# A change to a kernel

A Trainium2 kernel in raw Bass. Each change is traced through the code before it is run; then its result is given, and at the end why.

## The inputs

The reference program's inputs, by name, type and shape:

~~~text
L0_attn_x: float32 [1, 1024, 256]
L0_attn_Wq: float32 [16, 256, 16]
L0_attn_bq: float32 [16, 16]
L0_attn_Wk: float32 [16, 256, 16]
L0_attn_bk: float32 [16, 16]
L0_attn_Wv: float32 [16, 256, 16]
L0_attn_bv: float32 [16, 16]
L0_attn_Wo: float32 [256, 256]
L0_attn_bo: float32 [256]
L0_ffn_router_w: float32 [32, 256]
L0_ffn_router_b: float32 [32]
L0_ffn_gate_w: float32 [32, 192, 256]
L0_ffn_up_w: float32 [32, 192, 256]
L0_ffn_down_w: float32 [32, 256, 192]
L0_ffn_shared_gate_w: float32 [192, 256]
L0_ffn_shared_up_w: float32 [192, 256]
L0_ffn_shared_down_w: float32 [256, 192]
L1_attn_wq: float32 [256, 256]
L1_attn_wk: float32 [256, 256]
L1_attn_wv: float32 [256, 256]
L1_attn_wo: float32 [256, 256]
L1_ffn_w_norm: float32 [256]
L1_ffn_w_router: float32 [256, 32]
L1_ffn_w_gate: float32 [32, 256, 176]
L1_ffn_w_up: float32 [32, 256, 176]
L1_ffn_w_down: float32 [32, 176, 256]
L1_ffn_sw_gate: float32 [256, 704]
L1_ffn_sw_up: float32 [256, 704]
L1_ffn_sw_down: float32 [704, 256]
L1_ffn_w_shared_gate: float32 [256, 1]
~~~

## The kernel

This version passes the check below. Parts that the changes do not touch are left out, as marked.

~~~python
import numpy as np
import concourse.bass as bass
from concourse import mybir
from contextlib import ExitStack
F32 = mybir.dt.float32
BF16 = mybir.dt.bfloat16
I32 = mybir.dt.int32
U32 = mybir.dt.uint32
ALU = mybir.AluOpType
ACT = mybir.ActivationFunctionType
AX = mybir.AxisListType
P = 128
T = 1024
NT = T // P
D = 256
KD = D // P
H = 16
DH = D // H
HG = 4
NG = H // HG
CH = 512
NC = T // CH
TPC = CH // P
E = 32
K = 4
SCALE = DH ** -0.5
LN_EPS = 1e-5
RMS_EPS = 1e-6
BIG = 1.0e30
SKIP = float(1 << 20)
CAP = 128
PARTS = 3
Q_PARTS = ((0, 3, 0), (3, 3, 1), (6, 1, 2))
K_PARTS = ((0, 3), (3, 3), (6, 1))
NPROD = 7
KQ = NPROD * DH
NSH = 2
KX = KQ + NSH
ONES_AT = KQ // 32 * 32
INTER = (192, 176)
CHUNK = (96, 88)
SHARED = (192, 704)
TILES = (64, 32)
E0 = (0, TILES[0])
R0 = (0, TILES[0] // 4)
NR = (E, E + 1)
RING = 4
SLOTS_AT = D
GATES_AT = D + K
TOKEN_AT = D + 2 * K
W = TOKEN_AT + 1
def exp_steps():
    return [(c, b) for c in range(NC) for b in range(TPC * (c + 1))]
STEPS = exp_steps()
NSTEP = len(STEPS)
def max_units():
    units = []
    for i in range(NT):
        if i >= TPC:
            units += [(0, i, hh, 1, 0, CH) for hh in range(HG)]
        w = (i % TPC + 1) * P
        n = {1: 4, 2: 2, 3: 1, 4: 1}[w // P]
        units += [(1, i, hh, n, (i // TPC) * CH, w) for hh in range(0, HG, n)]
    return units
MAX_UNITS = max_units()
NMAX = len(MAX_UNITS)
RB = 3
PB = 3
# ... lines 69 to 89 left out
SCHEDULE = schedule()
UNITS = [x for x in SCHEDULE if x[0] in ("max", "rows", "turn")]
UNIT_NO = {x: n for n, x in enumerate(UNITS)}
EMPTIED = [sum(y[0] != "rows" for y in UNITS[:n + 1]) for n in range(len(UNITS))]
ROWS_DONE = [sum(y[0] == "rows" for y in UNITS[:n + 1]) for n in range(len(UNITS))]
DIAGONAL = [b >= TPC * c for c, b in STEPS]
def masked_steps(st):
    g, s = divmod(st, NSTEP)
    return g * sum(DIAGONAL) + sum(DIAGONAL[:s + 1])
class Chain:
    def __init__(self, eng, sem):
        self.eng, self.sem, self.n = eng, sem, 0
    def step(self, ins):
        self.n += 1
        ins.then_inc(self.sem, 1)
    def wait(self):
        self.eng.wait_ge(self.sem, self.n)
    def link(self, ins):
        self.step(ins)
        self.wait()
def build(nc, a, out):
    ctx = ExitStack()
    with ctx:
        sems = {}
        def S(name):
            if name not in sems:
                sems[name] = ctx.enter_context(nc.semaphore(name))
            return sems[name]
        def sb(name, shape, dt=F32):
            return ctx.enter_context(nc.sbuf_tensor(name, shape, dt))
        qk_parts = [nc.dram_tensor(f"qk_parts{L}", (2, PARTS, DH, H, T), BF16).ap() for L in range(2)]
        slot_rows = [nc.dram_tensor(f"slot_rows{L}", (TILES[L] * P, W), F32).ap() for L in range(2)]
        acc = [[nc.dram_tensor(f"acc{L}_{x}", (T + P, D), F32).ap() for x in range(2)] for L in range(2)]
# ... lines 123 to 129 left out
        before = sb("before", [P, P], BF16)
# ... lines 131 to 140 left out
        bias_v = sb("bias_v", [P, D])
        bias_o = sb("bias_o", [P, D])
        cos_t = sb("cos_t", [P, T])
        sin_t = sb("sin_t", [P, T])
        V = sb("V", [P, NT, H, 32])
        w_sgu = sb("w_sgu", [P, KD, 2 * SHARED[1]])
        w_sdn = sb("w_sdn", [P, 8, D])
        w_rt = sb("w_rt", [P, KD, E + 1])
        b_rt = sb("b_rt", [P, E])
        w_nm = sb("w_nm", [P, D])
        QA = sb("QA", [P, H, T], BF16)
        KA = sb("KA", [P, H, T], BF16)
        X = sb("X", [P, 10240])
# ... lines 154 to 165 left out
        KAf = KA[:, :, :].rearrange("p h t -> p (h t)").bitcast(F32)
        rows = X[:, 0:RING * W].rearrange("p (r n) -> p r n", r=RING)
        rowsT = X[:, 1088:1600].rearrange("p (r k n) -> p r k n", r=2, k=KD)
        eact = X[:, 1600:2112].rearrange("p (r n) -> p r n", r=2)
        esilu = X[:, 2112:2624].rearrange("p (r n) -> p r n", r=2)
        erows = X[:, 2624:3136].rearrange("p (r n) -> p r n", r=2)
        ssilu = X[:, 3072:4096].rearrange("p (r n) -> p r n", r=2)
        shout = X[:, 4096:6144].rearrange("p (t n) -> p t n", t=NT)
        sum_odd = X[:, 6144:8192].rearrange("p (t n) -> p t n", t=NT)
        onehot = X[:, 8192:9216].rearrange("p (t k e) -> p t k e", t=NT, k=K)
        prod = X[:, 9216:10240].rearrange("p (t k e) -> p t k e", t=NT, k=K)
        w_gu = KAf[:, 0:RING * 2 * KD * INTER[0]].rearrange("p (r n) -> p r n", r=RING)
        w_dn = KAf[:, RING * 768:RING * 768 + RING * 2 * D].rearrange("p (r n) -> p r n", r=RING)
        empty = sb("empty", [P, W])
        own_first = sb("own_first", [P, RING])
        pause = sb("pause", [P, RING])
        own = sb("own", [P, RING])
        mine = sb("mine", [P, RING, K])
        egate = sb("egate", [P, RING])
# ... lines 185 to 194 left out
        gate = sb("gate", [P, NT, K])
# ... lines 196 to 209 left out
        ps = ctx.enter_context(nc.psum_tensor("ps", [P, 8, CH], F32))
        block = ctx.enter_context(nc.Block())
        @block.sync
        def _(sp):
# ... lines 214 to 217 left out
            def attention_weights(L):
                sp.dma_start(w_qkv[:, :, :, :], a[f"qkv{L}"].rearrange("a (k p) n -> p a k n", p=P))\
                  .then_inc(S(f"w_qkv{L}"), 16)
            def output_weights(L):
                sp.dma_start(w_o[:, :, :], a[f"wo{L}"].rearrange("(k p) n -> p k n", p=P)).then_inc(S(f"w_o{L}"), 16)
            def row_of(dst, name, sem):
                n = dst.shape[1]
                sp.dma_start(dst[:, :], a[name].rearrange("(o n) -> o n", o=1).broadcast_to([P, n])).then_inc(sem, 16)
            def expert_constants(L):
                n = 2 * SHARED[L]
                sp.dma_start(w_rt[:, :, 0:NR[L]], a[f"router{L}"].rearrange("(k p) n -> p k n", p=P))\
                  .then_inc(S(f"w_router{L}"), 16)
                sp.dma_start(w_sgu[:, :, 0:n], a[f"sgu{L}"]).then_inc(S(f"w_shared{L}"), 16)
                sp.dma_start(w_sdn[0:CHUNK[L], 0:SHARED[L] // CHUNK[L], :],
                             a[f"sdn{L}"].rearrange("(c p) n -> p c n", p=CHUNK[L])).then_inc(S(f"w_shared{L}"), 16)
            def empty_slots(L, i):
                sp.dma_start(slot_rows[L][i * P:(i + 8) * P, :].rearrange("(t p) d -> p t d", p=P),
                             empty[:, :].rearrange("p (o d) -> p o d", o=1).broadcast_to([P, 8, W]))\
                  .then_inc(S(f"slots_empty{L}"), 16)
            def zero_sums(L):
                sp.dma_start(acc[L][0][T:T + P, :], empty[:, 0:D]).then_inc(S(f"acc_start{L}"), 16)
                sp.dma_start(acc[L][1].rearrange("(t p) d -> p t d", p=P),
                             empty[:, 0:D].rearrange("p (o d) -> p o d", o=1).broadcast_to([P, NT + 1, D]))\
                  .then_inc(S(f"acc_start{L}"), 16)
# ... lines 242 to 244 left out
            for L in range(2):
# ... lines 246 to 248 left out
                for m in range(KD):
# ... lines 250 to 255 left out
                    if m == 0:
                        sp.wait_ge(S("consts" if L == 0 else "k_ones1"), 1)
                    for g in range(2 * m, 2 * m + 2):
                        hs = slice(HG * g, HG * (g + 1))
# ... lines 260 to 282 left out
                        for i in range(16 * g, 16 * g + 16, 8):
                            empty_slots(0, i)
                        empty_slots(1, 8 * g)
                if L == 0:
                    zero_sums(0)
                    zero_sums(1)
                ng, nd = KD * 2 * INTER[L], 2 * D
                def weights_in(r, e):
                    sp.dma_start(w_gu[:, r, 0:ng], a[f"gu{L}"][bass.ds(e, 1)].rearrange("o p n -> (o p) n"))\
                      .then_inc(S(f"w_gu_{r}"), 16)
                    sp.dma_start(w_dn[0:CHUNK[L], r, 0:nd], a[f"dn{L}"][bass.ds(e, 1)].rearrange("o p n -> (o p) n"))\
                      .then_inc(S(f"w_dn_{r}"), 16)
                def experts_of(i):
                    if L == 1:
                        return [i + r for r in range(RING)]
                    return [sp.value_load(texp_i[0:1, bass.ds(i + r, 1)], min_val=0, max_val=E - 1)
                            for r in range(RING)]
                sp.wait_ge(S(f"attn_proj{L}"), NT)
# ... lines 301 to 306 left out
                with sp.Fori(RING, TILES[L] - RING + 1, RING) as i0:
                    for r, e in enumerate(experts_of(i0)):
                        sp.wait_ge(S("e_down"), E0[L] + i0 + (r - RING + 1))
                        weights_in(r, e)
                for x in range(2):
                    sp.wait_ge(S(f"added_{x}"), 16 * (E0[L] + TILES[L]) // 2)
                for n in range(NC):
                    for x, dst in enumerate((shout, sum_odd)):
# ... lines 315 to 325 left out
        def _(pool):
# ... lines 327 to 358 left out
            for L in range(2):
# ... lines 360 to 386 left out
                def add_rows(blk, r):
                    i = blk * RING + r
                    pool.wait_ge(S("e_sb"), E0[L] + i + 1)
                    pool.tensor_tensor(pause[:, r:r + 1], empty[:, 0:1], empty[:, 1:2], ALU.add).then_inc(S("e_seen"), 1)
                    pool.wait_ge(S(f"acc_start{L}"), 16 * 3)
                    pool.indirect_dma_start(
                        out=acc[L][r % 2], out_offset=bass.IndirectOffsetOnAxis(ap=token[:, r:r + 1], axis=0),
                        in_=erows[:, r % 2, :], in_offset=None,
                        compute_op=ALU.add).then_inc(S(f"added_{r % 2}"), 16)
# ... lines 396 to 401 left out
        def _(pe):
            pe.wait_ge(S("consts"), 1)
            def transposes(tag, src, ready):
                for n in range(NC):
                    pe.wait_ge(*ready[n])
                    for k in range(KD):
                        for i in range(TPC):
                            mm = pe.transpose(ps[:, KD * n + k, i * P:(i + 1) * P],
                                              src[:, TPC * n + i, k * P:(k + 1) * P], identf[:, :])
                        mm.then_inc(S(f"xTp_{tag}"), 1)
            for L in range(2):
# ... lines 413 to 513 left out
                    if i >= 4:
                        pe.wait_ge(S(f"ao_sb{L}"), i - 3)
                    for k in range(KD):
                        mm = pe.matmul(ps[:, 4 + i % 4, 0:D], xT[:, k, i * P:(i + 1) * P], w_o[:, k, :],
                                       start=(k == 0), stop=(k == KD - 1))
                    mm.then_inc(S(f"attn_proj{L}"), 1)
                C = CHUNK[L]
                transposes(f"f{L}", xn, [(S(f"xn_f{L}"), TPC * (n + 1)) for n in range(NC)])
                pe.wait_ge(S(f"w_router{L}"), 16)
                pe.wait_ge(S(f"xT_f{L}"), KD * NC)
                pe.wait_ge(S(f"ao_sb{L}"), NT)
                for i in range(NT):
                    for k in range(KD):
                        mm = pe.matmul(ps[:, 4, i * NR[L]:(i + 1) * NR[L]], xT[:, k, i * P:(i + 1) * P],
                                       w_rt[:, k, 0:NR[L]], start=(k == 0), stop=(k == KD - 1))
                mm.then_inc(S(f"logits_ps{L}"), 1)
                pe.wait_ge(S(f"w_shared{L}"), 32)
                nsc = SHARED[L] // C
                def shared_up(u):
                    n, j = divmod(u, nsc)
                    if u >= 2:
                        pe.wait_ge(S(f"s_act{L}"), u - 1)
                    for x in range(2):
                        col = x * SHARED[L] + j * C
                        for k in range(KD):
                            mm = pe.matmul(ps[0:C, 2 * (u % 2) + x, :], w_sgu[:, k, col:col + C],
                                           xT[:, k, n * CH:(n + 1) * CH], start=(k == 0), stop=(k == KD - 1))
                    mm.then_inc(S(f"s_gu{L}"), 1)
                shared_up(0)
                shared_up(1)
                pe.wait_ge(S(f"picked{L}"), 1)
                for i in range(NT):
                    for j in range(i + 1):
                        mm = pe.matmul(ps[:, 5, i * E:(i + 1) * E], (ones if j < i else before)[:, :],
                                       picked[:, j, :], start=(j == 0), stop=(j == i))
                for j in range(NT):
# ... lines 550 to 552 left out
                for u in range(2, nsc * NC):
                    shared_up(u)
                actv = acts[:, 0:nsc * T].rearrange("p (c t) -> p c t", c=nsc)
                for i in range(NT):
                    pe.wait_ge(S(f"s_act{L}"), nsc * (i // TPC + 1))
                    if i >= 2:
                        pe.wait_ge(S(f"sh_sb{L}"), i - 1)
                    for j in range(nsc):
                        mm = pe.matmul(ps[:, 6 + i % 2, 0:D], actv[0:C, j, i * P:(i + 1) * P],
                                       w_sdn[0:C, j, :], start=(j == 0), stop=(j == nsc - 1))
                    mm.then_inc(S(f"sh_down{L}"), 1)
                I2 = INTER[L]
                def e_transpose(blk, r, first):
                    i = blk * RING + r
                    pe.wait_ge(S(f"rows_{r}"), 16 * (R0[L] + blk + 1))
                    if not (first and r < 2):
                        pe.wait_ge(S("rowsT"), E0[L] + i - 1)
                    for k in range(KD):
                        mm = pe.transpose(ps[:, r % 2, k * P:(k + 1) * P], rows[:, r, k * P:(k + 1) * P], identf[:, :])
                    mm.then_inc(S("e_tr"), 1)
                def e_up(blk, r, first):
                    i = blk * RING + r
                    pe.wait_ge(S("rowsT"), E0[L] + i + 1)
                    pe.wait_ge(S(f"w_gu_{r}"), 16 * (R0[L] + blk + 1))
                    if not (first and r < 2):
                        pe.wait_ge(S("e_act"), E0[L] + i - 1)
                    for x in range(2):
                        for j in range(2):
                            for k in range(KD):
                                col = (k * 2 + x) * I2 + j * C
                                mm = pe.matmul(ps[0:C, 2 + r % 2, (2 * x + j) * P:(2 * x + j + 1) * P],
                                               w_gu[:, r, col:col + C], rowsT[:, r % 2, k, :],
                                               start=(k == 0), stop=(k == KD - 1))
                    mm.then_inc(S("e_up"), 1)
                def e_down(blk, r, first):
                    i = blk * RING + r
                    pe.wait_ge(S("e_act"), E0[L] + i + 1)
                    pe.wait_ge(S(f"w_dn_{r}"), 16 * (R0[L] + blk + 1))
                    if not (first and r < 2):
                        pe.wait_ge(S("e_sb"), E0[L] + i - 1)
                    for j in range(2):
                        mm = pe.matmul(ps[:, 4 + r % 2, 0:D], eact[0:C, r % 2, j * P:(j + 1) * P],
                                       w_dn[0:C, r, j * D:(j + 1) * D], start=(j == 0), stop=(j == 1))
                    mm.then_inc(S("e_down"), 1)
                def e_block(blk, first, last):
                    for r in range(RING):
                        if not (last and r == RING - 1):
                            e_transpose(blk + (r + 1) // RING, (r + 1) % RING, first and r + 1 < RING)
                        e_up(blk, r, first)
                        if not (first and r == 0):
                            e_down(blk + (-1 if r == 0 else 0), (r - 1) % RING, first)
                pe.wait_ge(S(f"logits_sb{L}"), 1)
                pe.wait_ge(S(f"dest_done{L}"), 1)
                pe.wait_ge(S(f"s_act{L}"), nsc * NC)
                pe.wait_ge(S(f"sh_sb{L}"), NT)
                e_transpose(0, 0, True)
# ... lines 609 to 614 left out
        def _(act):
            for L in range(2):
                def xT_copy(tag):
                    for n in range(NC):
                        for k in range(KD):
                            u = KD * n + k
                            act.wait_ge(S(f"xTp_{tag}"), u + 1)
                            nc.scalar.activation(xT[:, k, n * CH:(n + 1) * CH], ps[:, u, :], ACT.Copy)\
                              .then_inc(S(f"xT_{tag}"), 1)
                xT_copy(f"a{L}")
                if L == 0:
                    act.wait_ge(S("bias_qkv"), 32)
                if L == 1:
                    act.wait_ge(S("summed0"), NC)
                for m in range(KD):
                    for j in range(2):
                        for n in range(NC):
                            u = (m * 2 + j) * NC + n
                            act.wait_ge(S(f"qk_ps{L}"), u + 1)
                            dst = qkf[:, j, m, n * CH:(n + 1) * CH]
                            if L == 0:
# ... lines 636 to 639 left out
                    for part in range(2):
                        for j in range(2):
                            n = 2 * m + j
                            if part == 0 and L == 0:
                                act.wait_ge(S(f"qk_sb{L}"), (n + 1) * NC)
                            if part == 0 and L == 1:
                                act.wait_ge(S("roped"), n + 1)
                            if part == 1:
                                act.wait_ge(S(f"parts_r1_{L}"), n + 1)
                            nc.scalar.activation(parts[:, j, m, part, :], qkf[:, j, m, :], ACT.Copy)\
                              .then_inc(S(f"parts_p{part + 1}_{L}"), 1)
                act.wait_ge(S(f"parts_out{L}"), 16 * 2 * KD * PARTS)
                def exps(st, p):
                    c, b = STEPS[st % NSTEP]
                    off = max(0, b * P - c * CH)
                    act.wait_ge(S(f"sc{L}"), 2 * st + p + 1)
                    if p == 0 and st >= PB:
                        act.wait_ge(S(f"pv{L}"), st - PB + 1)
                    nc.scalar.activation(probs[:, st % PB, 2 * p:2 * p + 2, off:CH], ps[:, 4 + 2 * p:6 + 2 * p, off:CH],
                                         ACT.Exp, scale=SCALE).then_inc(S(f"exp{L}"), 1)
                def pv_copy(n):
                    g, c = divmod(n, NC)
                    act.wait_ge(S(f"pv{L}"), NSTEP * g + (TPC if c == 0 else NSTEP))
                    if n >= 2:
                        act.wait_ge(S(f"unit{L}"), UNIT_NO[("turn", n - 2)] + 1)
                    nc.scalar.activation(pv_sb[:, n % 2, :], ps[:, RB, :], ACT.Copy).then_inc(S(f"pv_sb{L}"), 1)
                for x in SCHEDULE:
                    if x[0] == "score":
                        exps(*x[1:])
                    elif x[0] == "rows":
                        _, g, c = x
                        act.wait_ge(S(f"unit{L}"), UNIT_NO[x] + 1)
                        if g >= 1:
                            act.wait_ge(S(f"max_rows{L}"), 16 * NSH * g)
                        nc.scalar.activation(mT[:, c * CH:(c + 1) * CH], ps[0:NSH * HG, UNIT_NO[x] % RB, :],
                                             ACT.Copy).then_inc(S(f"maxT{L}"), 1)
                    elif x[0] == "weigh":
                        g, s = divmod(x[1], NSTEP)
                        if s in (TPC - 1, NSTEP - 1):
                            pv_copy(NC * g + (s == NSTEP - 1))
                xT_copy(f"y{L}")
                xT_copy(f"f{L}")
                C = CHUNK[L]
                nsc = SHARED[L] // C
                act.wait_ge(S(f"less_top{L}"), 1)
                nc.scalar.activation(gate[:, :, :], gate[:, :, :], ACT.Exp).then_inc(S(f"gate_exp{L}"), 1)
                if L == 1:
                    nc.scalar.activation(gall[:, :, :], gall[:, :, :], ACT.Exp).then_inc(S(f"gate_exp{L}"), 1)
                    nc.scalar.activation(sgate[:, :], lg[:, :, E], ACT.Tanh, scale=0.5).then_inc(S("sgate"), 1)
                for u in range(nsc * NC):
                    act.wait_ge(S(f"s_gu{L}"), u + 1)
                    if u >= 2:
                        act.wait_ge(S(f"s_act{L}"), u - 1)
                    nc.scalar.activation(ssilu[0:C, u % 2, :], ps[0:C, 2 * (u % 2), :], ACT.Silu)\
                      .then_inc(S(f"s_silu{L}"), 1)
                if L == 0:
                    for i in range(NT):
                        act.wait_ge(S("sh_down0"), i + 1)
                        nc.scalar.activation(shout[:, i, :], ps[:, 6 + i % 2, 0:D], ACT.Copy).then_inc(S("sh_sb0"), 1)
                def e_tile(blk, r, first):
                    i = blk * RING + r
                    act.wait_ge(S("e_tr"), E0[L] + i + 1)
                    if not (first and r < 2):
                        act.wait_ge(S("e_up"), E0[L] + i - 1)
                    nc.scalar.activation(rowsT[:, r % 2, :, :].rearrange("p k n -> p (k n)"),
                                         ps[:, r % 2, 0:D], ACT.Copy).then_inc(S("rowsT"), 1)
                def e_silu(blk, r, first):
                    i = blk * RING + r
                    act.wait_ge(S("e_up"), E0[L] + i + 1)
                    if not (first and r < 2):
                        act.wait_ge(S("e_act"), E0[L] + i - 1)
                    nc.scalar.activation(esilu[0:C, r % 2, :], ps[0:C, 2 + r % 2, 0:2 * P], ACT.Silu)\
                      .then_inc(S("e_silu"), 1)
                def rows_in(blk, r):
                    act.dma_start(rows[:, r, :], slot_rows[L][bass.ds((blk * RING + r) * P, P), :])\
                       .then_inc(S(f"rows_{r}"), 16)
                def e_block(blk, first, last):
                    for r in range(RING):
                        if not (last and r == RING - 1):
                            e_tile(blk + (r + 1) // RING, (r + 1) % RING, first and r + 1 < RING)
                        e_silu(blk, r, first)
                        if not last:
                            act.wait_ge(S("e_tr"), E0[L] + blk * RING + r + 1)
                            act.wait_ge(S("e_pick"), 2 * (E0[L] + blk * RING + r) + 2)
                            rows_in(blk + 1, r)
                act.wait_ge(S(f"scattered{L}"), 16 * NT * K)
                if L == 0:
                    act.wait_ge(S("tile_expert"), 1)
                for r in range(RING):
                    rows_in(0, r)
# ... lines 730 to 735 left out
        def _(dve):
            ch = Chain(dve, S("dve_own"))
            v = nc.vector
            def inv_sqrt(dst, src, eps, t0, t1):
                y, half, sq = dst[:, t0:t1], rs_half[:, t0:t1], rs_sq[:, t0:t1]
                ch.link(v.tensor_scalar(half, src, eps, None, ALU.add))
                ch.link(v.tensor_scalar(y.bitcast(I32), half.bitcast(I32), -0.5, float(0x5F3759DF), ALU.mult, ALU.add))
                ch.link(v.tensor_scalar(half, half, -0.5, None, ALU.mult))
                for _ in range(3):
                    ch.link(v.tensor_tensor(sq, y, y, ALU.mult))
                    ch.link(v.tensor_tensor(sq, sq, half, ALU.mult))
                    ch.link(v.scalar_tensor_tensor(y, sq, 1.5, y, ALU.add, ALU.mult))
            def row_stats(src, tiles):
                t0, t1 = tiles[0], tiles[-1] + 1
                for i in tiles:
                    ch.step(v.bn_stats(stats[:, i, :], src[:, i, :]))
                ch.wait()
                for i in tiles:
                    ch.step(v.bn_aggr(mv[:, i, :], stats[:, i, :]))
                ch.wait()
                inv_sqrt(rstd, mv[:, t0:t1, 1], LN_EPS, t0, t1)
            def norm(dst, src, i):
                return v.tensor_scalar(dst[:, i, 0:D], src[:, i, :], mv[:, i, 0:1], rstd[:, i:i + 1],
                                       ALU.subtract, ALU.mult)
            halves = (list(range(0, TPC)), list(range(TPC, NT)))
            for L in range(2):
# ... lines 762 to 802 left out
                for x in UNITS:
# ... lines 804 to 807 left out
                    if x[0] == "max":
# ... lines 809 to 813 left out
                        if u == NMAX - 1:
# ... lines 815 to 818 left out
                            v.scalar_tensor_tensor(nb[:, :, 1, :], mx[:, 1, :, :], -1.0, nb[:, :, 0, :],
                                                   ALU.mult, ALU.subtract).then_inc(S(f"neg_max{L}"), 1)
                    else:
                        g, c = divmod(x[1], NC)
                        t = ps[:, n % RB, :].rearrange("p (i h d) -> p i h d", i=TPC, h=HG)
                        ch.link(v.reciprocal(rden[:, c, :, :], t[:, :, :, DH]))
                        v.tensor_tensor(
# ... lines 826 to 828 left out
                            rden[:, c, :, :].rearrange("p i (h o) -> p i h o", o=1).broadcast_to([P, TPC, HG, DH]),
                            ALU.mult).then_inc(S(f"unit_out{L}"), 1)
                if L == 0:
                    dve.wait_ge(S("bias_o"), 48)
                for tiles in halves:
# ... lines 834 to 852 left out
                    else:
# ... lines 854 to 866 left out
                        for i in tiles:
                            v.scalar_tensor_tensor(xn[:, i, 0:D], hb[:, i, :], msq[:, i:i + 1], w_nm[:, :],
                                                   ALU.mult, ALU.mult).then_inc(S(f"xn_f{L}"), 1)
                dve.wait_ge(S(f"logits_ps{L}"), 1)
                lps = ps[:, 4, 0:NT * NR[L]].rearrange("p (t e) -> p t e", t=NT)
# ... lines 872 to 874 left out
                else:
                    ins = v.tensor_copy(lg[:, :, :], lps)
                ins.then_inc(S(f"logits_sb{L}"), 1)
                dve.wait_ge(S(f"logits_sb{L}"), 1)
                for i in range(NT):
# ... lines 880 to 892 left out
                if L == 1:
# ... lines 894 to 896 left out
                    ch.wait()
                ins.then_inc(S(f"less_top{L}"), 1)
                dve.wait_ge(S(f"ranks{L}"), 1)
                rank = ps[:, 5, 0:NT * E].rearrange("p (t e) -> p t e", t=NT)
# ... lines 901 to 943 left out
                    m3 = tmap.rearrange("p (i e) -> p i e", i=TILES[0])
                    ch.link(v.tensor_tensor(
                        m3, iota_t[:, :].rearrange("p (i o) -> p i o", o=1).broadcast_to([1, TILES[0], E]),
                        tend[0:1, :].rearrange("p (o e) -> p o e", o=1).broadcast_to([1, TILES[0], E]), ALU.is_ge))
                    ch.link(v.tensor_reduce(texp, m3, AX.X, ALU.add))
                    v.tensor_scalar(texp_i[:, :], texp, float(E - 1), None, ALU.min).then_inc(S("tile_expert"), 1)
                C = CHUNK[L]
                nsc = SHARED[L] // C
                actv = acts[:, 0:nsc * T].rearrange("p (c t) -> p c t", c=nsc)
                for u in range(nsc * NC):
                    n, j = divmod(u, nsc)
                    dve.wait_ge(S(f"s_silu{L}"), u + 1)
                    v.tensor_tensor(actv[0:C, j, n * CH:(n + 1) * CH], ps[0:C, 2 * (u % 2) + 1, :],
                                    ssilu[0:C, u % 2, :], ALU.mult).then_inc(S(f"s_act{L}"), 1)
                if L == 1:
                    for i in range(NT):
                        dve.wait_ge(S("sh_down1"), i + 1)
                        v.scalar_tensor_tensor(shout[:, i, :], ps[:, 6 + i % 2, 0:D], sgate[:, i:i + 1], hb[:, i, :],
                                               ALU.mult, ALU.add).then_inc(S("sh_sb1"), 1)
                def e_pick(blk, r, first):
                    i = blk * RING + r
                    dve.wait_ge(S(f"rows_{r}"), 16 * (R0[L] + blk + 1))
                    if not (first and L == 0):
                        dve.wait_ge(S(f"added_{r % 2}"), 16 * (E0[L] // 2 + 2 * blk + r // 2 - 1))
                        dve.wait_ge(S("e_seen"), E0[L] + i - RING + 1)
                    v.scalar_tensor_tensor(mine[:, r, :], rows[:, r, SLOTS_AT:GATES_AT], own[:, r:r + 1],
                                           rows[:, r, GATES_AT:TOKEN_AT], ALU.is_equal, ALU.mult).then_inc(S("e_pick"), 1)
                    v.tensor_copy(token[:, r:r + 1], rows[:, r, TOKEN_AT:W].bitcast(I32)).then_inc(S("e_pick"), 1)
                def e_gate(blk, r):
                    i = blk * RING + r
                    dve.wait_ge(S("e_pick"), 2 * (E0[L] + i) + 2)
                    v.tensor_reduce(egate[:, r:r + 1], mine[:, r, :], AX.X, ALU.add).then_inc(S("e_gate"), 1)
                def e_mult(blk, r, first):
                    i = blk * RING + r
                    dve.wait_ge(S("e_silu"), E0[L] + i + 1)
                    if not (first and r < 2):
                        dve.wait_ge(S("e_down"), E0[L] + i - 1)
                    v.tensor_tensor(eact[0:C, r % 2, :], ps[0:C, 2 + r % 2, 2 * P:4 * P], esilu[0:C, r % 2, :],
                                    ALU.mult).then_inc(S("e_act"), 1)
                def e_out(blk, r, first):
                    i = blk * RING + r
                    dve.wait_ge(S("e_down"), E0[L] + i + 1)
                    dve.wait_ge(S("e_gate"), E0[L] + i + 1)
                    if not (first and r < 2 and L == 0):
                        dve.wait_ge(S(f"added_{r % 2}"), 16 * (E0[L] // 2 + 2 * blk + r // 2))
                    v.tensor_scalar(erows[:, r % 2, :], ps[:, 4 + r % 2, 0:D], egate[:, r:r + 1], None, ALU.mult)\
                     .then_inc(S("e_sb"), 1)
                def e_block(blk, first, last):
                    for r in range(RING):
                        e_pick(blk, r, first)
                        e_mult(blk, r, first)
                        e_gate(blk, r)
                        if not (first and r == 0):
                            e_out(blk + (-1 if r == 0 else 0), (r - 1) % RING, first)
                    if not last:
                        v.tensor_scalar(own[:, :], own[:, :], float(RING * P), None, ALU.add).then_inc(S("own"), 1)
                        dve.wait_ge(S("own"), L * (TILES[0] // RING - 1) + blk + 1)
# ... lines 1001 to 1006 left out
                for n, tiles in enumerate(halves):
# ... lines 1008 to 1016 left out
                    for i in tiles:
# ... lines 1018 to 1020 left out
                        else:
                            ins.then_inc(S("final"), 1)
                    if L == 0:
                        ch.wait()
def kernel(**inputs):
# ... lines 1026 to 1034 left out
    d["bqk"] = np.stack([g[f"L0_attn_{n}"].reshape(KD, P) for n in ("bq", "bk")]).transpose(2, 0, 1)
    d["bv"] = g["L0_attn_bv"].reshape(D)
    d["bo"] = g["L0_attn_bo"]
    d["router_b"] = g["L0_ffn_router_b"]
    d["w_norm"] = g["L1_ffn_w_norm"]
    d["router0"] = g["L0_ffn_router_w"].T
    d["router1"] = np.concatenate([g["L1_ffn_w_router"], g["L1_ffn_w_shared_gate"]], axis=1)
    def up(gate, upw):
        both = np.stack([gate, upw], axis=-2)
        s = both.shape
        both = both.reshape(s[:-3] + (KD, P) + s[-2:])
        n = both.ndim
        return both.transpose(tuple(range(n - 4)) + (n - 3, n - 4, n - 2, n - 1))
    def down(w, c):
        return w.reshape(E, -1, c, D).transpose(0, 2, 1, 3).reshape(E, c, -1)
    d["gu0"] = up(g["L0_ffn_gate_w"].transpose(0, 2, 1), g["L0_ffn_up_w"].transpose(0, 2, 1)).reshape(E, P, -1)
    d["gu1"] = up(g["L1_ffn_w_gate"], g["L1_ffn_w_up"]).reshape(E, P, -1)
    d["dn0"] = down(g["L0_ffn_down_w"].transpose(0, 2, 1), CHUNK[0])
    d["dn1"] = down(g["L1_ffn_w_down"], CHUNK[1])
    d["sgu0"] = up(g["L0_ffn_shared_gate_w"].T, g["L0_ffn_shared_up_w"].T).reshape(P, KD, -1)
    d["sgu1"] = up(g["L1_ffn_sw_gate"], g["L1_ffn_sw_up"]).reshape(P, KD, -1)
    d["sdn0"] = g["L0_ffn_shared_down_w"].T
    d["sdn1"] = g["L1_ffn_sw_down"]
    pos = np.arange(T, dtype=np.float32)[:, None]
    inv = (np.float32(10000.0) ** (-(np.arange(0, DH, 2, dtype=np.float32) / np.float32(DH)))).astype(np.float32)
    ang = np.repeat(pos * inv, 2, axis=1)
    sign = np.where(np.arange(DH) % 2 == 0, -1.0, 1.0).astype(np.float32)
    d["cos"] = np.tile(np.cos(ang).T, (P // DH, 1)).astype(np.float32)
    d["sin"] = np.tile((np.sin(ang) * sign).T, (P // DH, 1)).astype(np.float32)
    nc = bacc.Bacc("TRN2", target_bir_lowering=False, num_devices=1)
    arrays, args = {}, {}
    for name, x in d.items():
        x = np.ascontiguousarray(x)
        arrays[f"in_{name}"] = x
        args[name] = nc.dram_tensor(f"in_{name}", x.shape, mybir.dt.from_np(x.dtype), kind="ExternalInput").ap()
    out = nc.dram_tensor("out_x", (T, D), F32, kind="ExternalOutput").ap()
# ... lines 1071 to 1074 left out
~~~

## The check

Each version is built for the chip and then run in the instruction-level simulator with its race detector on. The run must end, and the outputs must be finite and agree with the reference within bounds. A version can fail by a data race, a semaphore race, a deadlock, NaN or inf, wrong values, a read of memory that it has not written, or a refusal by the build. The simulator fills memory that was never written with NaN and refuses most reads of bytes that still belong to an earlier tile.

## Change 1, to the kernel above

~~~diff
--- before.py
+++ after.py
@@ -38,8 +38,12 @@
 KX = KQ + NSH
 ONES_AT = KQ // 32 * 32
 INTER = (192, 176)
-CHUNK = (96, 88)
 SHARED = (192, 704)
+HALF = P // 2
+FULL = 1
+SFULL = tuple(w // P for w in SHARED)
+UPC = 2 * FULL + 1
+EW = KD * UPC * P + D
 TILES = (64, 32)
 E0 = (0, TILES[0])
 R0 = (0, TILES[0] // 4)
@@ -144,7 +148,7 @@
         sin_t = sb("sin_t", [P, T])
         V = sb("V", [P, NT, H, 32])
         w_sgu = sb("w_sgu", [P, KD, 2 * SHARED[1]])
-        w_sdn = sb("w_sdn", [P, 8, D])
+        w_sdn = sb("w_sdn", [P, SFULL[1] + 1, D])
         w_rt = sb("w_rt", [P, KD, E + 1])
         b_rt = sb("b_rt", [P, E])
         w_nm = sb("w_nm", [P, D])
@@ -174,8 +178,8 @@
         sum_odd = X[:, 6144:8192].rearrange("p (t n) -> p t n", t=NT)
         onehot = X[:, 8192:9216].rearrange("p (t k e) -> p t k e", t=NT, k=K)
         prod = X[:, 9216:10240].rearrange("p (t k e) -> p t k e", t=NT, k=K)
-        w_gu = KAf[:, 0:RING * 2 * KD * INTER[0]].rearrange("p (r n) -> p r n", r=RING)
-        w_dn = KAf[:, RING * 768:RING * 768 + RING * 2 * D].rearrange("p (r n) -> p r n", r=RING)
+        w_ex = KAf[:, 0:RING * EW].rearrange("p (r n) -> p r n", r=RING)
+        w_rest = KAf[:, RING * EW:RING * (EW + D)].rearrange("p (r n) -> p r n", r=RING)
         empty = sb("empty", [P, W])
         own_first = sb("own_first", [P, RING])
         pause = sb("pause", [P, RING])
@@ -224,12 +228,14 @@
                 n = dst.shape[1]
                 sp.dma_start(dst[:, :], a[name].rearrange("(o n) -> o n", o=1).broadcast_to([P, n])).then_inc(sem, 16)
             def expert_constants(L):
-                n = 2 * SHARED[L]
+                n, f = (2 * SFULL[L] + 1) * P, SFULL[L]
                 sp.dma_start(w_rt[:, :, 0:NR[L]], a[f"router{L}"].rearrange("(k p) n -> p k n", p=P))\
                   .then_inc(S(f"w_router{L}"), 16)
                 sp.dma_start(w_sgu[:, :, 0:n], a[f"sgu{L}"]).then_inc(S(f"w_shared{L}"), 16)
-                sp.dma_start(w_sdn[0:CHUNK[L], 0:SHARED[L] // CHUNK[L], :],
-                             a[f"sdn{L}"].rearrange("(c p) n -> p c n", p=CHUNK[L])).then_inc(S(f"w_shared{L}"), 16)
+                sp.dma_start(w_sdn[:, 0:f, :], a[f"sdn{L}"][0:f * P, :].rearrange("(c p) n -> p c n", p=P))\
+                  .then_inc(S(f"w_shared{L}"), 16)
+                sp.dma_start(w_sdn[0:SHARED[L] - f * P, f, :], a[f"sdn{L}"][f * P:SHARED[L], :])\
+                  .then_inc(S(f"w_shared{L}"), 16)
             def empty_slots(L, i):
                 sp.dma_start(slot_rows[L][i * P:(i + 8) * P, :].rearrange("(t p) d -> p t d", p=P),
                              empty[:, :].rearrange("p (o d) -> p o d", o=1).broadcast_to([P, 8, W]))\
@@ -286,12 +292,12 @@
                 if L == 0:
                     zero_sums(0)
                     zero_sums(1)
-                ng, nd = KD * 2 * INTER[L], 2 * D
+                rest = INTER[L] - P
                 def weights_in(r, e):
-                    sp.dma_start(w_gu[:, r, 0:ng], a[f"gu{L}"][bass.ds(e, 1)].rearrange("o p n -> (o p) n"))\
-                      .then_inc(S(f"w_gu_{r}"), 16)
-                    sp.dma_start(w_dn[0:CHUNK[L], r, 0:nd], a[f"dn{L}"][bass.ds(e, 1)].rearrange("o p n -> (o p) n"))\
-                      .then_inc(S(f"w_dn_{r}"), 16)
+                    sp.dma_start(w_ex[:, r, :], a[f"ex{L}"][bass.ds(e, 1)].rearrange("o p n -> (o p) n"))\
+                      .then_inc(S(f"w_ex_{r}"), 16)
+                    sp.dma_start(w_rest[0:rest, r, :], a[f"dn{L}"][bass.ds(e, 1)].rearrange("o p n -> (o p) n"))\
+                      .then_inc(S(f"w_rest_{r}"), 16)
                 def experts_of(i):
                     if L == 1:
                         return [i + r for r in range(RING)]
@@ -517,7 +523,6 @@
                         mm = pe.matmul(ps[:, 4 + i % 4, 0:D], xT[:, k, i * P:(i + 1) * P], w_o[:, k, :],
                                        start=(k == 0), stop=(k == KD - 1))
                     mm.then_inc(S(f"attn_proj{L}"), 1)
-                C = CHUNK[L]
                 transposes(f"f{L}", xn, [(S(f"xn_f{L}"), TPC * (n + 1)) for n in range(NC)])
                 pe.wait_ge(S(f"w_router{L}"), 16)
                 pe.wait_ge(S(f"xT_f{L}"), KD * NC)
@@ -527,16 +532,17 @@
                         mm = pe.matmul(ps[:, 4, i * NR[L]:(i + 1) * NR[L]], xT[:, k, i * P:(i + 1) * P],
                                        w_rt[:, k, 0:NR[L]], start=(k == 0), stop=(k == KD - 1))
                 mm.then_inc(S(f"logits_ps{L}"), 1)
-                pe.wait_ge(S(f"w_shared{L}"), 32)
-                nsc = SHARED[L] // C
+                pe.wait_ge(S(f"w_shared{L}"), 48)
+                srest, erest = SHARED[L] - SFULL[L] * P, INTER[L] - P
+                nsc = SFULL[L] + 1
                 def shared_up(u):
                     n, j = divmod(u, nsc)
                     if u >= 2:
                         pe.wait_ge(S(f"s_act{L}"), u - 1)
-                    for x in range(2):
-                        col = x * SHARED[L] + j * C
+                    for x in range(2 if j < SFULL[L] else 1):
+                        col = (x * SFULL[L] + j if j < SFULL[L] else 2 * SFULL[L]) * P
                         for k in range(KD):
-                            mm = pe.matmul(ps[0:C, 2 * (u % 2) + x, :], w_sgu[:, k, col:col + C],
+                            mm = pe.matmul(ps[:, 2 * (u % 2) + x, :], w_sgu[:, k, col:col + P],
                                            xT[:, k, n * CH:(n + 1) * CH], start=(k == 0), stop=(k == KD - 1))
                     mm.then_inc(S(f"s_gu{L}"), 1)
                 shared_up(0)
@@ -558,10 +564,10 @@
                     if i >= 2:
                         pe.wait_ge(S(f"sh_sb{L}"), i - 1)
                     for j in range(nsc):
-                        mm = pe.matmul(ps[:, 6 + i % 2, 0:D], actv[0:C, j, i * P:(i + 1) * P],
-                                       w_sdn[0:C, j, :], start=(j == 0), stop=(j == nsc - 1))
+                        rows_j = P if j < SFULL[L] else srest
+                        mm = pe.matmul(ps[:, 6 + i % 2, 0:D], actv[0:rows_j, j, i * P:(i + 1) * P],
+                                       w_sdn[0:rows_j, j, :], start=(j == 0), stop=(j == nsc - 1))
                     mm.then_inc(S(f"sh_down{L}"), 1)
-                I2 = INTER[L]
                 def e_transpose(blk, r, first):
                     i = blk * RING + r
                     pe.wait_ge(S(f"rows_{r}"), 16 * (R0[L] + blk + 1))
@@ -573,26 +579,25 @@
                 def e_up(blk, r, first):
                     i = blk * RING + r
                     pe.wait_ge(S("rowsT"), E0[L] + i + 1)
-                    pe.wait_ge(S(f"w_gu_{r}"), 16 * (R0[L] + blk + 1))
+                    pe.wait_ge(S(f"w_ex_{r}"), 16 * (R0[L] + blk + 1))
                     if not (first and r < 2):
-                        pe.wait_ge(S("e_act"), E0[L] + i - 1)
-                    for x in range(2):
-                        for j in range(2):
-                            for k in range(KD):
-                                col = (k * 2 + x) * I2 + j * C
-                                mm = pe.matmul(ps[0:C, 2 + r % 2, (2 * x + j) * P:(2 * x + j + 1) * P],
-                                               w_gu[:, r, col:col + C], rowsT[:, r % 2, k, :],
-                                               start=(k == 0), stop=(k == KD - 1))
+                        pe.wait_ge(S("e_act"), 2 * (E0[L] + i - 1))
+                    for m in range(UPC):
+                        for k in range(KD):
+                            col = (k * UPC + m) * P
+                            mm = pe.matmul(ps[:, 2 + r % 2, m * P:(m + 1) * P], w_ex[:, r, col:col + P],
+                                           rowsT[:, r % 2, k, :], start=(k == 0), stop=(k == KD - 1))
                     mm.then_inc(S("e_up"), 1)
                 def e_down(blk, r, first):
                     i = blk * RING + r
-                    pe.wait_ge(S("e_act"), E0[L] + i + 1)
-                    pe.wait_ge(S(f"w_dn_{r}"), 16 * (R0[L] + blk + 1))
+                    pe.wait_ge(S("e_act"), 2 * (E0[L] + i) + 2)
+                    pe.wait_ge(S(f"w_rest_{r}"), 16 * (R0[L] + blk + 1))
                     if not (first and r < 2):
                         pe.wait_ge(S("e_sb"), E0[L] + i - 1)
-                    for j in range(2):
-                        mm = pe.matmul(ps[:, 4 + r % 2, 0:D], eact[0:C, r % 2, j * P:(j + 1) * P],
-                                       w_dn[0:C, r, j * D:(j + 1) * D], start=(j == 0), stop=(j == 1))
+                    pe.matmul(ps[:, 4 + r % 2, 0:D], eact[:, r % 2, 0:P], w_ex[:, r, KD * UPC * P:EW],
+                              start=True, stop=False)
+                    mm = pe.matmul(ps[:, 4 + r % 2, 0:D], eact[0:erest, r % 2, P:2 * P], w_rest[0:erest, r, :],
+                                   start=False, stop=True)
                     mm.then_inc(S("e_down"), 1)
                 def e_block(blk, first, last):
                     for r in range(RING):
@@ -679,8 +684,8 @@
                             pv_copy(NC * g + (s == NSTEP - 1))
                 xT_copy(f"y{L}")
                 xT_copy(f"f{L}")
-                C = CHUNK[L]
-                nsc = SHARED[L] // C
+                srest, erest = SHARED[L] - SFULL[L] * P, INTER[L] - P
+                nsc = SFULL[L] + 1
                 act.wait_ge(S(f"less_top{L}"), 1)
                 nc.scalar.activation(gate[:, :, :], gate[:, :, :], ACT.Exp).then_inc(S(f"gate_exp{L}"), 1)
                 if L == 1:
@@ -690,8 +695,12 @@
                     act.wait_ge(S(f"s_gu{L}"), u + 1)
                     if u >= 2:
                         act.wait_ge(S(f"s_act{L}"), u - 1)
-                    nc.scalar.activation(ssilu[0:C, u % 2, :], ps[0:C, 2 * (u % 2), :], ACT.Silu)\
-                      .then_inc(S(f"s_silu{L}"), 1)
+                    if u % nsc < SFULL[L]:
+                        ins = nc.scalar.activation(ssilu[:, u % 2, :], ps[:, 2 * (u % 2), :], ACT.Silu)
+                    else:
+                        ins = nc.scalar.activation(ssilu[HALF:HALF + srest, u % 2, :], ps[0:srest, 2 * (u % 2), :],
+                                                   ACT.Silu)
+                    ins.then_inc(S(f"s_silu{L}"), 1)
                 if L == 0:
                     for i in range(NT):
                         act.wait_ge(S("sh_down0"), i + 1)
@@ -707,9 +716,10 @@
                     i = blk * RING + r
                     act.wait_ge(S("e_up"), E0[L] + i + 1)
                     if not (first and r < 2):
-                        act.wait_ge(S("e_act"), E0[L] + i - 1)
-                    nc.scalar.activation(esilu[0:C, r % 2, :], ps[0:C, 2 + r % 2, 0:2 * P], ACT.Silu)\
-                      .then_inc(S("e_silu"), 1)
+                        act.wait_ge(S("e_act"), 2 * (E0[L] + i - 1))
+                    nc.scalar.activation(esilu[:, r % 2, 0:P], ps[:, 2 + r % 2, 0:P], ACT.Silu).then_inc(S("e_silu"), 1)
+                    nc.scalar.activation(esilu[HALF:HALF + erest, r % 2, P:2 * P], ps[0:erest, 2 + r % 2, 2 * P:3 * P],
+                                         ACT.Silu).then_inc(S("e_silu"), 1)
                 def rows_in(blk, r):
                     act.dma_start(rows[:, r, :], slot_rows[L][bass.ds((blk * RING + r) * P, P), :])\
                        .then_inc(S(f"rows_{r}"), 16)
@@ -947,14 +957,20 @@
                         tend[0:1, :].rearrange("p (o e) -> p o e", o=1).broadcast_to([1, TILES[0], E]), ALU.is_ge))
                     ch.link(v.tensor_reduce(texp, m3, AX.X, ALU.add))
                     v.tensor_scalar(texp_i[:, :], texp, float(E - 1), None, ALU.min).then_inc(S("tile_expert"), 1)
-                C = CHUNK[L]
-                nsc = SHARED[L] // C
+                srest, erest = SHARED[L] - SFULL[L] * P, INTER[L] - P
+                nsc = SFULL[L] + 1
                 actv = acts[:, 0:nsc * T].rearrange("p (c t) -> p c t", c=nsc)
                 for u in range(nsc * NC):
                     n, j = divmod(u, nsc)
                     dve.wait_ge(S(f"s_silu{L}"), u + 1)
-                    v.tensor_tensor(actv[0:C, j, n * CH:(n + 1) * CH], ps[0:C, 2 * (u % 2) + 1, :],
-                                    ssilu[0:C, u % 2, :], ALU.mult).then_inc(S(f"s_act{L}"), 1)
+                    if j < SFULL[L]:
+                        ins = v.tensor_tensor(actv[:, j, n * CH:(n + 1) * CH], ps[:, 2 * (u % 2) + 1, :],
+                                              ssilu[:, u % 2, :], ALU.mult)
+                    else:
+                        up = slice(HALF, HALF + srest)
+                        ins = v.tensor_tensor(actv[0:srest, j, n * CH:(n + 1) * CH], ps[up, 2 * (u % 2), :],
+                                              ssilu[up, u % 2, :], ALU.mult)
+                    ins.then_inc(S(f"s_act{L}"), 1)
                 if L == 1:
                     for i in range(NT):
                         dve.wait_ge(S("sh_down1"), i + 1)
@@ -975,11 +991,15 @@
                     v.tensor_reduce(egate[:, r:r + 1], mine[:, r, :], AX.X, ALU.add).then_inc(S("e_gate"), 1)
                 def e_mult(blk, r, first):
                     i = blk * RING + r
-                    dve.wait_ge(S("e_silu"), E0[L] + i + 1)
+                    dve.wait_ge(S("e_silu"), 2 * (E0[L] + i) + 1)
                     if not (first and r < 2):
                         dve.wait_ge(S("e_down"), E0[L] + i - 1)
-                    v.tensor_tensor(eact[0:C, r % 2, :], ps[0:C, 2 + r % 2, 2 * P:4 * P], esilu[0:C, r % 2, :],
-                                    ALU.mult).then_inc(S("e_act"), 1)
+                    v.tensor_tensor(eact[:, r % 2, 0:P], ps[:, 2 + r % 2, P:2 * P], esilu[:, r % 2, 0:P], ALU.mult)\
+                     .then_inc(S("e_act"), 1)
+                    dve.wait_ge(S("e_silu"), 2 * (E0[L] + i) + 2)
+                    up = slice(HALF, HALF + erest)
+                    v.tensor_tensor(eact[0:erest, r % 2, P:2 * P], ps[up, 2 + r % 2, 2 * P:3 * P],
+                                    esilu[up, r % 2, P:2 * P], ALU.mult).then_inc(S("e_act"), 1)
                 def e_out(blk, r, first):
                     i = blk * RING + r
                     dve.wait_ge(S("e_down"), E0[L] + i + 1)
@@ -1040,19 +1060,20 @@
     d["router0"] = g["L0_ffn_router_w"].T
     d["router1"] = np.concatenate([g["L1_ffn_w_router"], g["L1_ffn_w_shared_gate"]], axis=1)
     def up(gate, upw):
-        both = np.stack([gate, upw], axis=-2)
-        s = both.shape
-        both = both.reshape(s[:-3] + (KD, P) + s[-2:])
-        n = both.ndim
-        return both.transpose(tuple(range(n - 4)) + (n - 3, n - 4, n - 2, n - 1))
-    def down(w, c):
-        return w.reshape(E, -1, c, D).transpose(0, 2, 1, 3).reshape(E, c, -1)
-    d["gu0"] = up(g["L0_ffn_gate_w"].transpose(0, 2, 1), g["L0_ffn_up_w"].transpose(0, 2, 1)).reshape(E, P, -1)
-    d["gu1"] = up(g["L1_ffn_w_gate"], g["L1_ffn_w_up"]).reshape(E, P, -1)
-    d["dn0"] = down(g["L0_ffn_down_w"].transpose(0, 2, 1), CHUNK[0])
-    d["dn1"] = down(g["L1_ffn_w_down"], CHUNK[1])
-    d["sgu0"] = up(g["L0_ffn_shared_gate_w"].T, g["L0_ffn_shared_up_w"].T).reshape(P, KD, -1)
-    d["sgu1"] = up(g["L1_ffn_sw_gate"], g["L1_ffn_sw_up"]).reshape(P, KD, -1)
+        n = gate.shape[-1] // P * P
+        fill = [(0, 0)] * (gate.ndim - 1) + [(0, HALF - (gate.shape[-1] - n))]
+        both = np.concatenate([gate[..., :n], upw[..., :n], np.pad(gate[..., n:], fill), np.pad(upw[..., n:], fill)],
+                              axis=-1)
+        return np.swapaxes(both.reshape(both.shape[:-2] + (KD, P, both.shape[-1])), -3, -2)
+    def expert(gate, upw, down):
+        return np.concatenate([up(gate, upw).reshape(E, P, -1), down[:, :P]], axis=-1)
+    down0 = g["L0_ffn_down_w"].transpose(0, 2, 1)
+    d["ex0"] = expert(g["L0_ffn_gate_w"].transpose(0, 2, 1), g["L0_ffn_up_w"].transpose(0, 2, 1), down0)
+    d["ex1"] = expert(g["L1_ffn_w_gate"], g["L1_ffn_w_up"], g["L1_ffn_w_down"])
+    d["dn0"] = down0[:, P:]
+    d["dn1"] = g["L1_ffn_w_down"][:, P:]
+    d["sgu0"] = up(g["L0_ffn_shared_gate_w"].T, g["L0_ffn_shared_up_w"].T)
+    d["sgu1"] = up(g["L1_ffn_sw_gate"], g["L1_ffn_sw_up"])
     d["sdn0"] = g["L0_ffn_shared_down_w"].T
     d["sdn1"] = g["L1_ffn_sw_down"]
     pos = np.arange(T, dtype=np.float32)[:, None]
~~~

### Trace

1. The diff in order.
- Constants: `CHUNK` goes; `HALF=64`, `FULL=1`, `SFULL=(1,5)`, `UPC=3`, `EW=2*3*128+256=1024` come.
- `w_sdn` goes from 8 to 6 chunks.
- `w_ex`/`w_rest` replace `w_gu`/`w_dn` in `KAf`.
- SP: three `w_shared` DMAs; `weights_in` increments `w_ex_r` and `w_rest_r`.
- PE: `w_shared` wait 48; `shared_up` on banks 0-3, shared down on 6/7, `e_up` on 2/3, `e_down` on 4/5.
- ACT: the silu of the rest chunk moves to partitions 64 up; `e_silu` has two increments per tile.
- DVE: products of the rest chunk; `e_mult` has two waits on `e_silu` and two `e_act` increments.
- Host: `up`, `expert`, `ex*`, `dn*`, `sgu*`.

2. Do the views fit? `KA` holds 16*1024 bf16, so `KAf` is 8192 words. `w_ex` takes 0:4096 and `w_rest` 4096:5120. The old views ended at 3072+2048=5120, the same end. `w_sdn` shrinks, so SBUF does not grow there.

3. Do host columns match device columns? Shared layer 0: 192 gives n=128 and a rest of 64, so 128+128+64+64=384=(2*1+1)*128. Layer 1: 640+640+64+64=1408=(2*5+1)*128, the width of `w_sgu`. After `swapaxes` the array is (P, KD, n), as the DMA takes it. Experts: `up` reshaped gives k*384+m*128, which is `(k * UPC + m) * P`; `down[:, :P]` follows at 768:1024, which is `KD * UPC * P:EW`. Layer 1's rest is 48, padded by 16 zeros per half, so up still starts at column 64. All agree.

4. Are the down weights complete before use? Layer 0: `sdn0[0:128]` goes to chunk 0 and rows 128:192 to `w_sdn[0:64,1]`. Layer 1: 640 rows, then 64. Three increments make 48, and `pe.wait_ge(S(f"w_shared{L}"), 48)` takes the full count. `w_rest[0:64]` or `[0:48]` is written by the DMA, and `e_down` reads `w_rest[0:erest]`, erest = 64 or 48. No unwritten row is read.

5. Can `weights_in` overwrite weights in use? `e_down` now reads `w_ex` as well as `w_rest`. For i0=4, r=0 the SP waits for `e_down` >= 4+0-3 = 1, so tile 0's last matmul is done; its `e_up` came earlier on PE, whose matmuls complete in program order. For i0=60, r=3 the count is 60, so tile 59 is done. Closed.

6. `shared_up` and its readers, layer 0, nsc=2. u=0: j=0, gate in bank 0, up in bank 1. u=1: j=1, only x=0, column 256, bank 2, gate on partitions 0:64 and up on 64:128. ACT reads `ps[0:64, 2]` into `ssilu[64:128, 1]`. DVE waits `s_silu` >= 2, then reads `ps[64:128, 2]` and `ssilu[64:128, 1]`, writing `actv[0:64, 1]`. u=2 on PE waits `s_act` >= 1, which frees banks 0 and 1. Last in layer 1: u=11, j=5, PE waits `s_act` >= 10, so u=9 is finished. Here the DVE wait covers the only silu of that u, so ACT and DVE never read one bank together for the same u. Closed by `dve.wait_ge(S(f"s_silu{L}"), u + 1)`.

7. Are the shifted operands legal? Starts are 0 or 64; 64+64=128 and 64+48=112 stay inside. Each DVE product has one PSUM and one SBUF input, so the limit of one PSUM tensor input holds, and both inputs start at 64. Only the output starts at 0. The Trainium skill's page on VectorE treats an output that starts in another quadrant as a reason to hold an instruction; its hang clause needs two SBUF tensor inputs. No refusal follows. Matmuls with K of 64 or 48 start both operands at partition 0.

8. PSUM groups: `e_up` closes each m over k before the next m, in columns 0:384 of one bank, so a later start clears no open group. `e_down` starts with K=128 and continues with K=64 or 48 on the same output. Both start at row 0, and M=128 covers every quadrant. Closed.

9. Counts of `e_act`, two per tile. Tile i-2 ends at 2*(E0+i-2)+2 = 2*(E0+i-1), as `e_up` and `e_silu` wait. i=2: 2. i=63: 124, after tile 61. Layer 1, i=2: 2*65=130, after its tile 0. `e_down` waits 2*(E0+i)+2, both products. `e_mult` waits `e_down` >= E0+i-1 before writing the `eact` slot. Counts close; the left-out loop lines call these functions and are not judged.

10. Now the split of `e_silu`. ACT issues
`nc.scalar.activation(esilu[:, r % 2, 0:P], ps[:, 2 + r % 2, 0:P], ACT.Silu)`
and then a silu reading `ps[0:erest, 2 + r % 2, 2 * P:3 * P]`, with no wait between them. Each increments `e_silu`. Does DVE wait for both before it touches that bank? Its first wait is `dve.wait_ge(S("e_silu"), 2 * (E0[L] + i) + 1)`. Tile 0: 1, met when the first silu completes. DVE then reads `ps[:, 2, P:2 * P]`, all 128 partitions.

11. At that moment ACT's second silu is next on its queue, reading `ps[0:64, 2, 256:384]`: bank 2, partitions 0:64. DVE's read is bank 2, partitions 0:128, columns 128:256. The wait for count 2 stands after DVE's first product, so nothing orders the two reads. Bytes differ, but the bank and quadrants 0 and 1 are the same. The Trainium skill's PSUM page states that ACT and DVE on one bank and quadrant at once collide, reads against reads included, also at disjoint columns. The old code had a single silu over 0:2P and DVE waited for it, so this overlap is new.

12. Is it only a rare schedule? ACT has no wait between the two silus, and DVE is normally blocked at count 1 when the first finishes. Middle tile i=30, r=2: bank 2, DVE released at 61, second silu still to raise 62. Last of layer 0, i=63: bank 3, counts 127 and 128. Layer 1's first: 129 and 130, rest 48, still quadrants 0 and 1. DVE's `e_down` wait concerns tile i-2 and can delay DVE, but for tiles 0 and 1 it is absent. The overlap comes up on nearly every tile.

13. Remaining: the second product reads `ps[64:.., 2P:3P]` and `esilu[64:.., P:2P]` after count 2, both written. PE rewrites the bank only after both products. `ssilu` shares 3072:3136 with `erows`, columns unchanged.

14. Layout, counts and initialisation agree, so wrong values, deadlock and unwritten reads are unlikely. The fault met is in the first expert tile: DVE's first product and ACT's second silu in one PSUM bank, unordered. The doubt is whether the check reports two reads of disjoint columns; the forecast is a PSUM bank conflict.

Verdict before the run: it fails with a data race (chance of passing: 34 in 100).

### Result

The version failed with a data race.

~~~text
PsumBankConflict: PSUM bank conflict (core 0): DVE READ(ps) and the earlier Activation READ(ps) both use PSUM bank 2, partitions 0-31, and nothing orders them: the earlier instruction is Activation instruction #161 and engine DVE is only synchronized with Activation instructions through #160.
Prior Instruction I-4775 : ACT Activation out=[dt.float32@X_set+657600:[[10240, 64], [1, 128]]] in=[dt.float32@ps_set+1280:[[4096, 64], [1, 128]], 0, 1, 0] func=ActivationFunctionType.Silu  update:S[e_silu]++1
Current Instruction I-6244 : DVE TensorTensor wait:S[e_silu]>=1 out=[dt.float32@X_set+1600:[[10240, 128], [1, 128]]] in=[dt.float32@ps_set+1152:[[4096, 128], [1, 128]], dt.float32@X_set+2112:[[10240, 128], [1, 128]]] op=AluOpType.mult  update:S[e_act]++1
~~~

## Trying a fix

Steps 10 and 11 found it: Activation #161, I-4775, is tile 0's second silu (ps+1280, bank 2 column 256); I-6244, waiting `e_silu` >= 1, is DVE's first product (ps+1152, column 128). The repair makes that wait count both silus, which also covers bank 3.

~~~diff
--- before.py
+++ after.py
@@ -992,10 +992,9 @@
                 def e_mult(blk, r, first):
                     i = blk * RING + r
-                    dve.wait_ge(S("e_silu"), 2 * (E0[L] + i) + 1)
+                    dve.wait_ge(S("e_silu"), 2 * (E0[L] + i) + 2)
                     if not (first and r < 2):
                         dve.wait_ge(S("e_down"), E0[L] + i - 1)
                     v.tensor_tensor(eact[:, r % 2, 0:P], ps[:, 2 + r % 2, P:2 * P], esilu[:, r % 2, 0:P], ALU.mult)\
                      .then_inc(S("e_act"), 1)
-                    dve.wait_ge(S("e_silu"), 2 * (E0[L] + i) + 2)
                     up = slice(HALF, HALF + erest)
                     v.tensor_tensor(eact[0:erest, r % 2, P:2 * P], ps[up, 2 + r % 2, 2 * P:3 * P],
~~~

Both products now follow both silus: tile 0 waits for 2, tile 63 for 128, layer 1's first for 130. ACT raises these counts without needing this tile's `e_act`, so no cycle arises. ACT and PE return to the bank only after both products. `shared_up` has one silu per unit and needs no change. The remaining risk is a later fault in the new layout or in left-out lines that the first message hid. Chance of passing: 88 in 100.

The patched version passed the check.

The run passed, so the message's pair is gone and no fault that it hid appeared; the patched version was not run on a chip. The patch cures the fault by real order. It gives up only the overlap of DVE's first product with ACT's second silu, the access that the bank forbids. The split into two silus and two products stays. The deleted second wait asked for the same count and had become redundant.

## Why change 1 failed

The rule is on the Trainium skill's PSUM page and in the message: two engines may not access one bank and quadrant at once, reads included. Before the change a single silu covered `0:2 * P`, and DVE waited for it. On a chip the failing version can be harmed: the page measures such overlapping reads raising `PSUM_COLLISION`, with mostly wrong data. This kernel on a chip: not run.

The trace in hindsight. The verdict before the first run was right, and steps 10 and 11 decided it. The result settles the doubt in step 14: two reads of disjoint columns are reported. One statement, at the end of step 12, goes further than the code. What follows from the code is that the order is missing on every tile. That the reads overlap in time on nearly every tile does not follow: `e_pick` stands before `e_mult` on DVE and waits for `rows_` and, past the first block of layer 0, for `added_` and `e_seen`, so DVE may arrive after both silus. The message names only the first pair. Step 9 took the calls in the left-out loop lines as given. The patched version shares the layout and the `e_act` counts closed in steps 2 to 9.

To carry over. When one ScalarE read of a PSUM bank is split into two instructions with separate increments, check that a VectorE access to that bank is ordered, before or after, against each of the two that shares a 32-partition quadrant with it, even where the columns differ and both only read. The same holds for any two of TensorE, ScalarE and VectorE.
